# A change to a kernel

A Trainium2 kernel in raw Bass. Each change is traced through the code before it is run; then its result is given, and at the end why.

## The inputs

The reference program's inputs, by name, type and shape:

~~~text
x: float32 [8, 56, 256]
ctx_1024: float32 [8, 1500, 128]
mask_BxS2_bf1: bool [8, 1500]
L0_xattn_Wq: float32 [256, 2048]
L0_xattn_Wk: float32 [128, 2048]
L0_xattn_Wv: float32 [128, 2048]
L0_xattn_Wo: float32 [2048, 256]
L0_xattn_gq: float32 [128]
L0_xattn_gk: float32 [128]
L0_ffn_w_fc: float32 [1024, 256]
L0_ffn_w_proj: float32 [256, 1024]
L1_xattn_Wq: float32 [256, 2048]
L1_xattn_Wk: float32 [128, 1024]
L1_xattn_Wv: float32 [128, 1024]
L1_xattn_Wo: float32 [2048, 256]
L1_ffn_gate_w: float32 [8, 256]
L1_ffn_w_gate: float32 [8, 256, 176]
L1_ffn_w_up: float32 [8, 256, 176]
L1_ffn_w_down: float32 [8, 176, 256]
L1_ffn_sw_gate: float32 [256, 352]
L1_ffn_sw_up: float32 [256, 352]
L1_ffn_sw_down: float32 [352, 256]
~~~

## The kernel

This version passes the check below. Parts that the changes do not touch are left out, as marked.

~~~python
import math
from contextlib import ExitStack
import concourse.bass as bass
from concourse import mybir
ALU = mybir.AluOpType
ACT = mybir.ActivationFunctionType
AX = mybir.AxisListType
F32 = mybir.dt.float32
F16 = mybir.dt.float16
U8 = mybir.dt.uint8
B, SQ, DM = 8, 56, 256
SK, CD = 1500, 128
H, HD = 16, 128
KV1 = 8
KP, KT = 125, 12
NT, TP = 4, 112
TOK = NT * TP
KK = DM // 128
HU = 8
QU = HU * SQ
QJ = QU // TP
NU = B * H // HU
SW = KT * QU
FF = 4 * DM
FO = FF // 128
E, EI = 8, 176
IT = 88
NHT = E * EI // IT
NST = 2 * EI // IT
EXPG = 3
NC = KT // EXPG
CH = EXPG * QU
NSC = 2
SHIFT = 11 * math.log(2.0)
NEG = -1.0e30
def wait(eng, sem, value):
    if isinstance(value, int) and value <= 0:
        return
    eng.wait_ge(sem, value)
def build(nc, x, ctx, mask, Wq0, Wk0, Wv0, Wo0, gq, gk, w_fc, w_proj,
          Wq1, Wk1, Wv1, Wo1, gate_w, w_gate, w_up, w_down, sw_gate, sw_up, sw_down, out):
    with ExitStack() as st:
        def sb(name, shape, dt=F32):
            return st.enter_context(nc.sbuf_tensor(name, shape, dt))
        def ps(name, shape, dt=F32):
            return st.enter_context(nc.psum_tensor(name, shape, dt))
        def sem(name):
            return st.enter_context(nc.semaphore(name))
        ctx_flat = sb("ctx16", [128, B * 2 * KT * CD], F16)[:, :]
        ctx16 = ctx_flat.rearrange("p (b l t c) -> p b l t c", b=B, l=2, t=KT)
        ctxT_flat = sb("ctxT", [128, 2 * B * KT * KP], F16)[:, :]
        ctxT = ctxT_flat.rearrange("p (l b t n) -> p l b t n", l=2, b=B, t=KT)
        S_flat = sb("S", [128, 2 * SW])[:, :]
        S = S_flat.rearrange("p (r n) -> p r n", r=2)
        qk_flat = sb("qk", [128, B * 2 * 2 * QU], F16)[:, :]
        qk = qk_flat.rearrange("p (g b l n) -> p b g l n", b=B, g=2, l=2)
# ... lines 57 to 71 left out
        rden = xn_flat[:, QU:2 * QU]
# ... lines 73 to 79 left out
        shift = sb("shift", [128, 1])
# ... lines 81 to 97 left out
        p_hi = [wbuf[0:KP, SW:SW + CH // 2].bitcast(F16).rearrange("p (t n) -> p t n", t=EXPG),
                xnT[0:KP, :, :].rearrange("p k n -> p (k n)")[:, 0:CH // 2].bitcast(F16)
                .rearrange("p (t n) -> p t n", t=EXPG)]
        def chunk(slot, c):
            return slots[slot][0:KP, c * CH:(c + 1) * CH].rearrange("p (t n) -> p t n", t=EXPG)
        def p_lo(slot, c):
            return slots[slot][0:KP, c * CH:c * CH + CH // 2].bitcast(F16).rearrange("p (t n) -> p t n", t=EXPG)
        def tiles(slot):
            return slots[slot][0:KP].rearrange("p (t n) -> p t n", t=KT)
        def slot_of(l, u):
            return (0, 2)[u % 2] if l == 0 else u % 3
        wq_sb = S0[:, 0:KK * H * HD].rearrange("p (k n) -> p k n", k=KK)
# ... lines 110 to 155 left out
            .rearrange("p (n d) -> p n d", d=DM)
        hT = S_flat[0:IT, 0:(NHT + NST) * TOK] \
            .rearrange("p (n t) -> p n t", t=TOK)
        pk = ps("pk", [128, 2, 1024])
        praw = ps("praw", [128, 2, 512])
        pA = ps("pA", [128, 512])
        pB = ps("pB", [128, 512])
        pA16 = pA[:, :].bitcast(F16)
        pB16 = pB[:, :].bitcast(F16)
        bank = [pk[:, 0, 0:512], pk[:, 0, 512:1024], pk[:, 1, 0:512], pk[:, 1, 512:1024]]
        PV0, DEN0 = pB[:, 0:QU], pA[:, 0:QU]
        def banks1(g):
            return bank[g][:, 0:QU], bank[2 + g][:, 0:QU]
        def fold_bank(l, n):
            return (praw[:, n % 2, :] if l == 0 or n % 4 < 2 else (pA, pB)[n % 2][:, :])[:, 0:TOK]
        ld_x, ld_g, ld_wk, ld_wq, ld_mask = sem("ld_x"), sem("ld_g"), sem("ld_wk"), sem("ld_wq"), sem("ld_mask")
        ld_ctx = [sem(f"ld_ctx{b}") for b in range(B)]
        ld_wvo = [sem(f"ld_wvo{l}") for l in range(2)]
        ld_wo_hi = [sem(f"ld_wo_hi{l}") for l in range(2)]
        ld_ffn, ld_wq1, ld_wk1, ld_moe, ld_wd = sem("ld_ffn"), sem("ld_wq1"), sem("ld_wk1"), sem("ld_moe"), sem("ld_wd")
        idz, consts, chain, pchain = sem("idz"), sem("consts"), sem("chain"), sem("pchain")
        ln_var, ln_rstd, xn_ready, xnT_ps, xnT_ready = (sem("ln_var"), sem("ln_rstd"), sem("xn_ready"),
                                                        sem("xnT_ps"), sem("xnT_ready"))
        ctxT_ps, ctxT_hi, ctxT_lo = sem("ctxT_ps"), sem("ctxT_hi"), sem("ctxT_lo")
        ctx_hi, ctx_lo = sem("ctx_hi"), sem("ctx_lo")
# ... lines 181 to 209 left out
        at = [Attn(0), Attn(1)]
# ... lines 211 to 222 left out
        def _(sp):
# ... lines 224 to 233 left out
            for b in range(2, B):
                wait(sp, ctxT_ps, 3 * (b - 1))
                wait(sp, ctx_lo, b - 1)
                sp.dma_start(stage[0:KP, b % 2], cv[:, b]).then_inc(ld_ctx[b], 16)
            wait(sp, k_ps, NU * KT)
            wait(sp, k_red, NU * KT)
            sp.dma_start(wv_sb, Wv0.rearrange("c (h d) -> c h d", h=H)).then_inc(ld_wvo[0], 16)
            wo0_v = Wo0.rearrange("(h d) n -> d h n", h=H)
            sp.dma_start(wo_lo, wo0_v[:, 0:HU, :]).then_inc(ld_wvo[0], 16)
            wait(sp, at[0].pv, NC * (NU - 1))
            sp.dma_start(wo_hi[0], wo0_v[:, HU:H, :]).then_inc(ld_wo_hi[0], 16)
            wait(sp, at[0].pv, NC * NU)
            sp.dma_start(wfc_sb, w_fc.rearrange("(o p) d -> p o d", p=128)).then_inc(ld_ffn, 16)
            sp.dma_start(wpj_sb, w_proj.rearrange("(o p) d -> p o d", p=128)).then_inc(ld_ffn, 16)
# ... lines 248 to 250 left out
            sp.dma_start(wq_sb, Wq1.rearrange("(k p) n -> p k n", p=128)).then_inc(ld_wq1, 16)
            wait(sp, at[1].pv, NC * (NU - 2))
            sp.dma_start(wv_sb[:, 0:KV1, :], Wv1.rearrange("c (h d) -> c h d", h=KV1)).then_inc(ld_wvo[1], 16)
            wo1_v = Wo1.rearrange("(h d) n -> d h n", h=H)
            sp.dma_start(wo_lo, wo1_v[:, 0:HU, :]).then_inc(ld_wvo[1], 16)
            wait(sp, at[1].pv, NC * (NU - 1))
            sp.dma_start(wo_hi[1], wo1_v[:, HU:H, :]).then_inc(ld_wo_hi[1], 16)
            wait(sp, at[1].raw, NU * KT)
            for e in range(E):
                sp.dma_start(wg_sb[:, e], w_gate[e].rearrange("(k p) i -> p k i", p=128)).then_inc(ld_moe, 16)
# ... lines 261 to 263 left out
            sp.dma_start(gw_sb, gate_w).then_inc(ld_moe, 16)
            wait(sp, at[1].pv, NC * NU)
            sp.dma_start(wd_sb[:, 0:NHT, :], w_down.rearrange("e (a p) d -> p (e a) d", p=IT)).then_inc(ld_wd, 16)
            sp.dma_start(wd_sb[:, NHT:NHT + NST, :], sw_down.rearrange("(a p) d -> p a d", p=IT)).then_inc(ld_wd, 16)
# ... lines 268 to 272 left out
        def _(pool):
# ... lines 274 to 281 left out
            pool.memset(ones16[:, :], 1.0).then_inc(consts, 1)
            pool.memset(shift[:, :], SHIFT).then_inc(consts, 1)
            pool.memset(half_bias[:, B:B + 3, :], 0.0).then_inc(consts, 1)
            pool.wait_ge(consts, 7)
            def ln_pow(n):
                pool.wait_ge(ln_var, n + 1)
                pool.tensor_tensor(lnr[:, :], lnv[:, :], mhalf[0:TP, :].broadcast_to([TP, NT]), ALU.pow).then_inc(ln_rstd, 1)
# ... lines 289 to 295 left out
            def subtract0(u, slot, c):
                pool.tensor_tensor(chunk(slot, c), chunk(slot, c),
                                   msp[:, :].unsqueeze(1).broadcast_to([KP, EXPG, QU]),
                                   ALU.subtract).then_inc(at[0].sub, 1)
            def sum_weights(l, u, slot, c, first):
                a, s = at[l], chunk(slot, c)
                pool.wait_ge(a.exp, NC * u + c + 1)
                steps = (NSC * EXPG - 1) * u
                for t in range(EXPG):
# ... lines 305 to 307 left out
                    if i == 1:
                        if not first:
                            pool.wait_ge(a.pv, NC * u - (0 if l == 0 else NC - 1 - NSC))
                    else:
                        pool.wait_ge(a.dsum, steps + i - 1)
                    pool.tensor_tensor(dacc, s[:, 0, :] if i == 1 else dacc, s[:, t, :], ALU.add).then_inc(a.dsum, 1)
            def low_halves(l, u, slot, c):
                a = at[l]
                pool.wait_ge(a.hi, NC * u + c + 1)
                if c < NSC:
                    pool.wait_ge(a.dsum, (NSC * EXPG - 1) * u + c * EXPG + EXPG - 1)
                pool.tensor_tensor(p_lo(slot, c), chunk(slot, c), p_hi[c % 2], ALU.subtract).then_inc(a.lo, 1)
            def unit0(u, slot, first):
                pool.wait_ge(at[0].msp, u + 1)
                subtract0(u, slot, 0)
                for c in range(NC):
                    if c + 1 < NC:
                        subtract0(u, slot, c + 1)
                    if c < NSC:
                        sum_weights(0, u, slot, c, first)
                    low_halves(0, u, slot, c)
            for g in range(2):
                unit0(g, slot_of(0, g), g == 0)
            with pool.Fori(1, B) as b:
                for g in range(2):
                    unit0(2 * b + g, slot_of(0, g), False)
            pool.wait_ge(at[0].pv, NC * NU)
            pool.wait_ge(mask_ready, 2)
            def mask_context(b):
                for l in range(2):
                    pool.tensor_tensor(ctx16[0:KP, b, l], ctx16[0:KP, b, l],
                                       mask_f[:, b, :].unsqueeze(2).broadcast_to([KP, KT, CD]),
                                       ALU.mult).then_inc(ctx_masked, 1)
# ... lines 341 to 346 left out
            def mask_bias(b, mb):
                pool.tensor_tensor(mbias[:, mb, :], half_bias[:, b, :], half_bias[:, b, :],
                                   ALU.add).then_inc(mbias_ready, 1)
            def unit1(b, g, mb, slot, first=False):
                u = 2 * b + g
                for c in range(NC):
                    if c < NSC:
                        sum_weights(1, u, slot, c, first)
                    low_halves(1, u, slot, c)
                if g == 1:
                    pool.wait_ge(at[1].score, KT * (u + 1))
                    mask_bias(b + 3, mb)
            for b in range(3):
# ... lines 360 to 362 left out
            with pool.Fori(0, 2) as i:
                for k in range(6):
                    unit1(3 * i + 2 + k // 2, k % 2, (2 + k // 2) % 3, slot_of(1, 4 + k))
            pool.wait_ge(at[1].raw, NU * KT)
            pool.memset(tri, 1.0).then_inc(pchain, 1)
            pool.wait_ge(pchain, 1)
# ... lines 369 to 372 left out
        def _(pe):
            def transpose(out_, in_, idn):
                k = in_.shape[0]
                return pe.transpose(out_, in_, idn[0:k, 0:k])
            def stream_T(n, ready, count):
                wait(pe, ready, count)
                for k in range(KK):
                    for j in range(NT):
                        mm = transpose(bank[2 + k][:, j * TP:(j + 1) * TP], xn[:, j, k * 128:(k + 1) * 128], ident)
                    mm.then_inc(xnT_ps, 1)
# ... lines 383 to 390 left out
            def context_T(b):
                pe.wait_ge(ld_ctx[b], 16)
                for q in range(3):
                    n = 3 * b + q
                    wait(pe, ctxT_lo, n - 1)
                    for i in range(4):
                        mm = transpose(praw[:, n % 2, i * KP:(i + 1) * KP], stage[0:KP, b % 2, 4 * q + i, :], ident)
                    mm.then_inc(ctxT_ps, 1)
            stream_T(0, xn_ready, NT)
            def fold(l, g):
                for i in range(HU):
                    n = l * H + g * HU + i
                    wait(pe, qk_lo, n - (1 if l == 0 else 3))
                    h = g * HU + i
                    w = wkT[0][:, h, :] if l == 0 else wkT[1][:, h // 2, :]
                    if l == 0 and i == 0:
                        pe.wait_ge(ctxT_lo, 12 + 12 * g)
                    pe.matmul(fold_bank(l, n), w, qT[l][:, i, :], start=True, stop=True).then_inc(qk_ps, 1)
            def queries(i):
                g, j = i // NT, i % NT
                wait(pe, qn_ready, i - 1)
                for n in range(2):
                    for k in range(KK):
                        mm = pe.matmul(pk[0:TP, i % 2, n * 512:(n + 1) * 512], xnT[:, k, j * TP:(j + 1) * TP],
                                       wq_sb[:, k, g * 1024 + n * 512:g * 1024 + (n + 1) * 512],
                                       start=(k == 0), stop=(k == KK - 1))
                mm.then_inc(q_ps, 1)
# ... lines 418 to 421 left out
            for i in range(2 * NT):
# ... lines 423 to 428 left out
                for n in range(2):
                    m = 2 * i + n
                    wait(pe, qT_ready, m - 1)
                    pt = pA if n == 0 else pB
                    for r in range(4):
                        hh = 4 * n + r
                        mm = transpose(pt[:, r * TP:(r + 1) * TP], qn[:, hh * 128:(hh + 1) * 128], ident)
                    mm.then_inc(qT_ps, 1)
                if i == NT - 1:
                    pe.wait_ge(qT_ready, 2 * NT)
                    fold(0, 0)
            def keys(b, g, before=None):
                u = 2 * b + g
                for t in range(KT):
                    if before:
                        before(t)
                    wait(pe, k_sq, u * KT + t - 1)
                    for n in range(2):
                        o = pk[0:KP, t % 2, n * 512:(n + 1) * 512]
                        c0 = g * 1024 + n * 512
                        for i, (lc, lw) in enumerate(((0, 0), (0, 1), (1, 0))):
                            mm = pe.matmul(o, ctxT[:, lc, b, t, :], wk16[:, lw, c0:c0 + 512],
                                           start=(i == 0), stop=(i == 2))
                    mm.then_inc(k_ps, 1)
            def scores(l, b, g, before=None):
                a, u = at[l], 2 * b + g
                for t in range(KT):
                    if before:
                        before(t)
                    wait(pe, a.score, u * KT + t - 1)
                    for i, (lc, lq) in enumerate(((0, 0), (0, 1), (1, 0))):
                        mm = pe.matmul(praw[0:KP, t % 2, 0:QU], ctxT[:, lc, b, t, :], qk[:, b, g, lq, :],
                                       start=(i == 0), stop=(i == 2))
                    mm.then_inc(a.raw, 1)
            def max_T(l, u):
                a = at[l]
                pe.wait_ge(a.mstep, (KT - 1) * (u + 1))
                for j in range(QJ):
                    mm = transpose(pA[0:TP, j * KP:(j + 1) * KP], macc[:, j * TP:(j + 1) * TP], ident)
                mm.then_inc(a.maccT, 1)
            def max_spread(l, u):
                a = at[l]
                pe.wait_ge(a.mcol, u + 1)
                for j in range(QJ):
                    mm = pe.transpose((pA, pB)[l][0:KP, j * TP:(j + 1) * TP], mcol[:, j:j + 1].broadcast_to([TP, KP]),
                                      ident[0:TP, 0:TP])
                mm.then_inc(a.mbc, 1)
            def weights(l, slot, c, den, stop):
                for t in range(EXPG):
                    pe.matmul(den, ones16[0:KP, :], p_hi[c % 2][:, t, :], start=False, stop=False)
                    mm = pe.matmul(den, ones16[0:KP, :], p_lo(slot, c)[:, t, :], start=False,
                                   stop=stop and t == EXPG - 1)
                return mm
            def attend(l, b, g, slot, c, pv, den, last=False):
                a, u = at[l], 2 * b + g
                if c == 0:
                    wait(pe, a.ac, u - l)
                pe.wait_ge(a.hi, NC * u + c + 1)
                for t in range(EXPG):
                    for lc in range(2):
                        pe.matmul(pv, ctx16[0:KP, b, lc, EXPG * c + t, :], p_hi[c % 2][:, t, :],
                                  start=(c == 0 and t == 0 and lc == 0), stop=False)
                pe.wait_ge(a.lo, NC * u + c + 1)
                for t in range(EXPG):
                    mm = pe.matmul(pv, ctx16[0:KP, b, 0, EXPG * c + t, :], p_lo(slot, c)[:, t, :],
                                   start=False, stop=(c == NC - 1 and t == EXPG - 1))
                if c == (NC - 1 if l == 0 else NSC):
                    if l == 0:
                        wait(pe, a.msp, (NU if last else u + 2))
                    pe.wait_ge(a.dsum, (NSC * EXPG - 1) * (u + 1))
                    pe.matmul(den, ones[0:KP, :], dacc, start=True, stop=False)
                if l == 1 and c >= NSC:
                    mm = weights(l, slot, c, den, c == NC - 1)
                if l == 0 and c == NC - 1:
                    for d in range(NSC, NC):
                        mm = weights(l, slot, d, den, d == NC - 1)
                mm.then_inc(a.pv, 1)
            pe.wait_ge(wk_lo, 1)
            pe.wait_ge(qn_ready, 2 * NT)
            keys(0, 0)
            pe.wait_ge(qT_ready, 4 * NT)
            fold(0, 1)
            pe.wait_ge(qk_lo, H)
            pe.wait_ge(ctx_lo, B)
            def step0(b, g, n):
                u = 2 * b + g
                bp, gp = (b, 0) if g == 1 else (b - 1, 1)
                def in_scores(t):
                    if t == 3 and n != 0:
                        max_spread(0, u - 1)
                    if t == 7 and n not in (0, 1):
                        attend(0, b - 1, g, slot_of(0, g), NC - 1, PV0, DEN0)
                def in_keys(t):
                    if t in (4, 9) and n != 0:
                        attend(0, bp, gp, slot_of(0, gp), t // 5, PV0, DEN0)
                scores(0, b, g, in_scores)
                if n != -1:
                    bn, gn = (b, 1) if g == 0 else (b + 1, 0)
                    keys(bn, gn, in_keys)
                else:
                    in_keys(4)
                    in_keys(9)
                if n != 0:
                    attend(0, bp, gp, slot_of(0, gp), 2, PV0, DEN0)
                    if n != 1:
                        pe.wait_ge(at[0].rden, u - 1)
                max_T(0, u)
            for g in range(2):
                step0(0, g, g)
            with pe.Fori(1, B - 1) as b:
                nc.disable_value_cache = True
                for g in range(2):
                    step0(b, g, None)
                nc.disable_value_cache = False
            step0(B - 1, 0, None)
            step0(B - 1, 1, -1)
            max_spread(0, NU - 1)
            attend(0, B - 1, 0, slot_of(0, 0), NC - 1, PV0, DEN0)
            for c in range(NC):
                if c == NC - 1:
                    pe.wait_ge(at[0].rden, NU - 1)
                attend(0, B - 1, 1, slot_of(0, 1), c, PV0, DEN0, last=True)
            def project(l):
                a = at[l]
                pe.wait_ge(a.ac, NU)
                pe.wait_ge(ld_wvo[l], 32)
                for h in range(H + 1):
                    if h < H:
                        wait(pe, a.oT, h - 1)
                        g, i = h // HU, h % HU
                        w = wv_sb[:, h, :] if l == 0 else wv_sb[:, h // 2, :]
                        pe.matmul(praw[:, h % 2, 0:TOK].rearrange("p (b q) -> p b q", b=B), w,
                                  acT[:, :, g, i * SQ:(i + 1) * SQ],
                                  start=True, stop=True).then_inc(a.oT_ps, 1)
                    if h > 0:
                        pe.wait_ge(a.oT, h)
                        if h == HU + 1:
                            pe.wait_ge(ld_wo_hi[l], 16)
                        w = wo_lo[:, h - 1, :] if h <= HU else wo_hi[l][:, h - 1 - HU, :]
                        for j in range(NT):
                            mm = pe.matmul(bank[j][0:TP, 0:DM], oT[l][:, (h - 1) % 2, j * TP:(j + 1) * TP],
                                           w, start=(h == 1), stop=(h == H))
                        if h == H:
                            mm.then_inc(a.y, 1)
                    if l == 0 and h == HU:
                        pe.wait_ge(wabs, 2)
                        pe.matmul(pA[:, 0:2], ones[:, :], wsum[:, :], start=True, stop=True).then_inc(wsum_ps, 1)
            project(0)
            pe.wait_ge(gam_ready, 1)
# ... lines 578 to 628 left out
            for g in range(2):
                for i in range(HU):
                    m = g * HU + i
                    wait(pe, qT_ready, 16 + m - 1)
                    for k in range(KK):
                        mm = pe.matmul(bank[m % 2][:, 0:TOK], wq_sb[:, k, m * 128:(m + 1) * 128], xnT[:, k, :],
                                       start=(k == 0), stop=(k == KK - 1))
                    mm.then_inc(qT_ps, 1)
# ... lines 637 to 639 left out
            def step1(b, g, slot, n):
                u = 2 * b + g
                def in_scores(t):
                    if t == 2 and n >= 1:
                        max_T(1, u - 1)
                    if t == 5 and n >= 1:
                        if n >= 2:
                            pe.wait_ge(at[1].sub, NC * (u - 1))
                        max_spread(1, u - 1)
                    if t > 0 and t % EXPG == 0 and n >= 2:
                        attend(1, b - 1, g, (slot + 1) % 3, t // EXPG - 1, *banks1(g))
                scores(1, b, g, in_scores)
                if n >= 2:
                    attend(1, b - 1, g, (slot + 1) % 3, NC - 1, *banks1(g))
            for u in range(4):
                step1(u // 2, u % 2, slot_of(1, u), u)
            with pe.Fori(0, 2) as i:
                nc.disable_value_cache = True
                for k in range(6):
                    step1(3 * i + 2 + k // 2, k % 2, slot_of(1, 4 + k), 9)
                nc.disable_value_cache = False
            max_T(1, NU - 1)
            for c in range(NC):
                attend(1, B - 1, 0, slot_of(1, NU - 2), c, *banks1(0))
                if c == 0:
                    pe.wait_ge(at[1].sub, NC * (NU - 1))
                    max_spread(1, NU - 1)
            for c in range(NC):
                attend(1, B - 1, 1, slot_of(1, NU - 1), c, *banks1(1))
            project(1)
            pe.wait_ge(ld_moe, 16 * (2 * E + 3))
            for k in range(KK):
                mm = transpose(pA[:, k * E:(k + 1) * E], gw_sb[:, k * 128:(k + 1) * 128], ident)
# ... lines 673 to 706 left out
        def _(act):
            act.wait_ge(ld_wk, 16)
            act.activation(wk16[:, 0, :], wk_sb, ACT.Copy, scale=16.0).then_inc(wk_hi, 1)
            def context_hi(b):
                for q in range(3):
                    n = 3 * b + q
                    act.wait_ge(ctxT_ps, n + 1)
                    act.activation(ctxT[:, 0, b, 4 * q:4 * q + 4, :].rearrange("p t n -> p (t n)"),
                                   praw[:, n % 2, 0:4 * KP], ACT.Copy).then_inc(ctxT_hi, 1)
            def stream_copy(n):
                for k in range(KK):
                    act.wait_ge(xnT_ps, KK * n + k + 1)
                    act.activation(xnT[:, k, :], bank[2 + k][:, 0:TOK], ACT.Copy).then_inc(xnT_ready, 1)
            stream_copy(0)
            def fold_hi(l, g):
                for i in range(HU):
                    n = l * H + g * HU + i
                    act.wait_ge(qk_ps, n + 1)
                    act.activation(qk[:, :, g, 0, i * SQ:(i + 1) * SQ],
                                   fold_bank(l, n).rearrange("p (b q) -> p b q", b=B),
                                   ACT.Copy).then_inc(qk_hi, 1)
            for g in range(2):
                for j in range(NT):
# ... lines 730 to 735 left out
                    for n in range(2):
                        m = 2 * i + n
                        act.wait_ge(qT_ps, m + 1)
                        if g == 1 and j == 0 and n == 0:
                            act.wait_ge(qk_ps, HU)
                        pt = pA if n == 0 else pB
                        act.activation(qT[0][:, 4 * n:4 * n + 4, j * TP:(j + 1) * TP],
                                       pt[:, 0:4 * TP].rearrange("p (h t) -> p h t", h=4),
                                       ACT.Copy).then_inc(qT_ready, 1)
                if g == 0:
                    fold_hi(0, 0)
            def square(u, t):
                act.wait_ge(k_ps, u * KT + t + 1)
                wait(act, k_red, u * KT + t - 1)
                act.activation(sq[0:KP, t % 2, :], pk[0:KP, t % 2, :], ACT.Square).then_inc(k_sq, 1)
            def exps(l, u, slot, c, first=False):
                a = at[l]
                act.wait_ge(a.sub, u * NC + c + 1)
                act.activation(chunk(slot, c), chunk(slot, c), ACT.Exp, bias=shift[0:KP, :]).then_inc(a.exp, 1)
                if not first or c > 1:
                    act.wait_ge(a.pv, NC * u + (max(0, c - 1) if l == 0 else c - 1))
                act.wait_ge(a.exp, u * NC + c + 1)
                act.activation(p_hi[c % 2], chunk(slot, c), ACT.Copy).then_inc(a.hi, 1)
            def copy_max(u):
                act.wait_ge(at[0].mbc, u + 1)
                act.activation(msp[:, :], pA[0:KP, 0:QU], ACT.Copy).then_inc(at[0].msp, 1)
            def key_r0(u):
                act.wait_ge(k_var, u + 1)
                act.activation(ktmp[:, :, :], ssq[:, :, :], ACT.Ln).then_inc(k_ln, 1)
                act.wait_ge(k_ln, u + 1)
                act.activation(krstd[:, :, :], ktmp[:, :, :], ACT.Exp, scale=-0.5).then_inc(k_r0, 1)
            act.wait_ge(wkT_ps, 4)
            act.wait_ge(wk_lo, 1)
            for t in range(KT):
                square(0, t)
            key_r0(0)
            act.wait_ge(ctx_lo, B)
            fold_hi(0, 1)
            def step0(b, g, n):
                u = 2 * b + g
                def exps0(c):
                    if n != 0:
                        exps(0, u - 1, slot_of(0, 1 - g), c, n == 1)
                if n != 0:
                    copy_max(u - 1)
                exps0(0)
                for t in range(KT):
                    if n != -1:
                        square(u + 1, t)
                    if t in (1, 6, 10):
                        exps0((1, 6, 10).index(t) + 1)
                if n != -1:
                    key_r0(u + 1)
            for g in range(2):
                step0(0, g, g)
            with act.Fori(1, B - 1) as b:
                for g in range(2):
                    step0(b, g, None)
            step0(B - 1, 0, None)
            step0(B - 1, 1, -1)
            copy_max(NU - 1)
            for c in range(NC):
                exps(0, NU - 1, slot_of(0, 1), c)
            def project(l):
                a = at[l]
                for h in range(H):
                    act.wait_ge(a.oT_ps, h + 1)
                    act.activation(oT[l][:, h % 2, :], praw[:, h % 2, 0:TOK], ACT.Copy).then_inc(a.oT, 1)
                    if l == 0 and h in (3, 5):
                        i = (h - 3) // 2
                        act.wait_ge(ld_ffn, 32)
                        wait(act, wabs, i)
                        act.activation(wabs_out, (wfc_sb, wpj_sb)[i].rearrange("p o d -> p (o d)"), ACT.Abs,
                                       accum_out=wsum[:, i:i + 1]).then_inc(wabs, 1)
            project(0)
            for k in range(KK):
                act.wait_ge(xnT_ps, KK + k + 1)
                act.activation(zT[:, 0, k, :], bank[2 + k][:, 0:TOK], ACT.Copy).then_inc(zT_hi, 1)
            act.wait_ge(gam_ready, 1)
            for j in range(NT):
                act.wait_ge(h_ps, j + 1)
                act.activation(hbuf[:, j, :], pk[0:TP, j % 2, :], ACT.Gelu, scale=gam[0:TP, 0:1]).then_inc(h_act, 1)
            for o in range(FO):
                act.wait_ge(hT_ps, o + 1)
                act.activation(hT16[:, 0, o, :], praw[:, o % 2, 0:TOK], ACT.Copy).then_inc(hT_hi, 1)
            for k in range(KK):
                act.wait_ge(xnT_ps, 2 * KK + k + 1)
                act.activation(xnT[:, k, :], bank[2 + k][:, 0:TOK], ACT.Copy).then_inc(xnT_ready, 1)
            for g in range(2):
                for i in range(HU):
                    m = g * HU + i
                    act.wait_ge(qT_ps, 16 + m + 1)
                    if g == 1 and i == 0:
                        act.wait_ge(qk_ps, H + HU)
                    act.activation(qT[1][:, i, :], bank[m % 2][:, 0:TOK], ACT.Copy).then_inc(qT_ready, 1)
                fold_hi(1, g)
            def step1(b, g, mb, slot, n):
                a, u = at[1], 2 * b + g
                if g == 0:
                    act.wait_ge(mbias_ready, b + 1)
                for t in range(KT):
                    if n >= 3 and t % EXPG == 0:
                        act.wait_ge(a.pv, NC * (u - 3) + t // EXPG + 1)
                    act.wait_ge(a.raw, u * KT + t + 1)
                    act.activation(tiles(slot)[:, t, :], praw[0:KP, t % 2, 0:QU], ACT.Identity,
                                   bias=mbias[:, mb, t:t + 1], scale=float(HD) ** -0.5).then_inc(a.score, 1)
                    if t % EXPG == EXPG - 1:
                        c = t // EXPG
                        if c < NC - 1 and n >= 2:
                            exps(1, u - 2, (slot + 1) % 3, c + 1, n == 2)
                        if c == NC - 1 and n >= 1:
                            exps(1, u - 1, (slot + 2) % 3, 0, n == 1)
            for u in range(4):
                step1(u // 2, u % 2, u // 2, slot_of(1, u), u)
            with act.Fori(0, 2) as i:
                for k in range(6):
                    step1(3 * i + 2 + k // 2, k % 2, (2 + k // 2) % 3, slot_of(1, 4 + k), 9)
            for c in range(1, NC):
                exps(1, NU - 2, slot_of(1, NU - 2), c)
            for c in range(NC):
                exps(1, NU - 1, slot_of(1, NU - 1), c)
            project(1)
            for k in range(KK):
                act.wait_ge(xnT_ps, 3 * KK + k + 1)
                act.activation(xnT[:, k, :], bank[2 + k][:, 0:TOK], ACT.Copy).then_inc(xnT_ready, 1)
            act.wait_ge(lg_sub, 1)
            act.activation(ex, lg, ACT.Exp).then_inc(lg_exp, 1)
            for n in range(NHT + NST):
                act.wait_ge(gu_ps, n + 1)
                wait(act, moeh, n - 1)
                act.activation(sil[:, n % 2, :], bank[2 * (n % 2)][0:IT, 0:TOK], ACT.Silu).then_inc(silu, 1)
        @block.vector
        def _(dve):
            links = [0]
            def link(ins):
                links[0] += 1
                ins.then_inc(chain, 1)
                dve.wait_ge(chain, links[0])
# ... lines 874 to 901 left out
            def context_lo(b):
                for q in range(3):
                    n = 3 * b + q
                    dve.wait_ge(ctxT_hi, n + 1)
                    dve.tensor_tensor(ctxT[:, 1, b, 4 * q:4 * q + 4, :].rearrange("p t n -> p (t n)"),
                                      praw[:, n % 2, 0:4 * KP],
                                      ctxT[:, 0, b, 4 * q:4 * q + 4, :].rearrange("p t n -> p (t n)"),
                                      ALU.subtract).then_inc(ctxT_lo, 1)
            def fold_lo(l, g):
                for i in range(HU):
                    n = l * H + g * HU + i
                    dve.wait_ge(qk_hi, n + 1)
                    dve.tensor_tensor(qk[:, :, g, 1, i * SQ:(i + 1) * SQ],
                                      fold_bank(l, n).rearrange("p (b q) -> p b q", b=B),
                                      qk[:, :, g, 0, i * SQ:(i + 1) * SQ], ALU.subtract).then_inc(qk_lo, 1)
            for g in range(2):
                for j in range(NT):
# ... lines 919 to 934 left out
            dve.tensor_scalar(half_bias[:, 0:B, :], mask_f[:, :, :], -NEG / 2, NEG / 2, ALU.mult,
                              ALU.add).then_inc(mask_ready, 1)
            def key_sum(u, t):
                dve.wait_ge(k_sq, u * KT + t + 1)
                dve.tensor_reduce(ssq[:, t, :], sq[0:KP, t % 2, :].rearrange("p (h d) -> p h d", h=HU),
                                  AX.X, ALU.add).then_inc(k_red, 1)
            def key_var(u):
                dve.wait_ge(k_red, KT * (u + 1))
                dve.tensor_scalar(ssq[:, :, :], ssq[:, :, :], 1.0 / 256.0, HD * 1e-5, ALU.mult,
                                  ALU.add).then_inc(k_var, 1)
            def max_step(l, u, slot, t):
                a = at[l]
                s = tiles(slot)
                dve.wait_ge(a.score, u * KT + t + 1)
                if t > 1:
                    dve.wait_ge(a.mstep, u * (KT - 1) + t - 1)
                else:
                    wait(dve, a.maccT, u)
                dve.tensor_tensor(macc[:, :], s[:, 0, :] if t == 1 else macc[:, :], s[:, t, :],
                                  ALU.max).then_inc(a.mstep, 1)
            def max_col(l, u):
                a = at[l]
                dve.wait_ge(a.maccT, u + 1)
                dve.tensor_reduce(mcol[:, :], pA[0:TP, 0:QJ * KP].rearrange("p (j s) -> p j s", j=QJ), AX.X,
                                  ALU.max).then_inc(a.mcol, 1)
            def subtract(l, u, slot, c):
                a = at[l]
                if c == 0:
                    dve.wait_ge(a.mbc, u + 1)
                s = chunk(slot, c)
                dve.tensor_tensor(s, s, pB[0:KP, 0:QU].unsqueeze(1).broadcast_to([KP, EXPG, QU]),
                                  ALU.subtract).then_inc(a.sub, 1)
            def finish(l, b, g, pv, den):
                a, u = at[l], 2 * b + g
                dve.wait_ge(a.pv, NC * (u + 1))
                if isinstance(u, int):
                    wait(dve, a.ac, u)
                dve.reciprocal(rden, den).then_inc(a.rden, 1)
                dve.wait_ge(a.rden, u + 1)
                dve.tensor_tensor(acT[:, b, g, :], pv, rden, ALU.mult).then_inc(a.ac, 1)
            def key_newton(u):
                r0, t, v = krstd[:, :, :], ktmp[:, :, :], ssq[:, :, :]
                dve.wait_ge(k_r0, u + 1)
                dve.scalar_tensor_tensor(out=t, in0=r0, scalar=-0.5, in1=r0, op0=ALU.mult,
                                         op1=ALU.mult).then_inc(k_newton, 1)
                dve.wait_ge(k_newton, 2 * u + 1)
                dve.tensor_tensor(t, t, v, ALU.mult).then_inc(k_newton, 1)
                dve.wait_ge(k_newton, 2 * u + 2)
                dve.scalar_tensor_tensor(out=r0, in0=t, scalar=1.5, in1=r0, op0=ALU.add,
                                         op1=ALU.mult).then_inc(k_rstd, 1)
            for t in range(KT):
                key_sum(0, t)
            key_var(0)
            fold_lo(0, 1)
            key_newton(0)
            def step0(b, g, n):
                a, u = at[0], 2 * b + g
                s = tiles(slot_of(0, g)).rearrange("p t (h q) -> p t h q", h=HU)
                dve.wait_ge(k_rstd, u + 1)
                if n == 0:
                    dve.wait_ge(qT_ps, 4 * NT)
                    dve.wait_ge(qk_ps, H)
                for t in range(KT):
                    if n not in (0, 1) and t % EXPG == 0 and t // EXPG < NC - 1:
                        dve.wait_ge(a.pv, NC * (u - 2) + (t // EXPG + 1 if t // EXPG < NSC else NC))
                    dve.wait_ge(a.raw, u * KT + t + 1)
                    dve.tensor_tensor(s[:, t, :, :], praw[0:KP, t % 2, 0:QU].rearrange("p (h q) -> p h q", h=HU),
                                      krstd[:, t, :].unsqueeze(2).broadcast_to([KP, HU, SQ]),
                                      ALU.mult).then_inc(a.score, 1)
                if n not in (0, 1):
                    finish(0, b - 1, g, PV0, DEN0)
                m = 1
                if n != -1:
                    for t in range(KT):
                        key_sum(u + 1, t)
                        if t in (3, 6, 9):
                            max_step(0, u, slot_of(0, g), m)
                            m += 1
                    key_var(u + 1)
                for t in range(m, KT):
                    max_step(0, u, slot_of(0, g), t)
                if n != -1:
                    key_newton(u + 1)
                max_col(0, u)
            for g in range(2):
                step0(0, g, g)
            with dve.Fori(1, B - 1) as b:
                for g in range(2):
                    step0(b, g, None)
            step0(B - 1, 0, None)
            step0(B - 1, 1, -1)
            for g in range(2):
                finish(0, B - 1, g, PV0, DEN0)
            def residual(l):
                dve.wait_ge(at[l].y, 1)
                for j in range(NT):
                    dve.tensor_tensor(x_sb[:, j, :], bank[j][0:TP, 0:DM], x_sb[:, j, :],
                                      ALU.add).then_inc(at[l].x, 1)
                dve.wait_ge(at[l].x, NT)
            dve.wait_ge(wsum_ps, 1)
            inv = 1.0 / float(FF * DM)
            dve.tensor_scalar(gam[:, :], pA[:, 0:2], inv, None, ALU.mult).then_inc(gam_ready, 1)
            dve.wait_ge(gam_ready, 1)
            dve.tensor_scalar(thr[:, 0, :], gam[:, :], 1e-6, 0.5, ALU.add, ALU.mult)
# ... lines 1039 to 1046 left out
            for q in range(8):
                dve.wait_ge(ternT_ps, q + 1)
                pt = (pA16 if q % 2 == 0 else pB16)[:, 0:512]
                if q < 4:
                    dve.tensor_copy(fcT[:, q // 2, 512 * (q % 2):512 * (q % 2) + 512], pt).then_inc(ternT, 1)
# ... lines 1052 to 1054 left out
            def clip_absmax(src, j, ready):
                dve.tensor_scalar(src[:, j, :], src[:, j, :], amx[:, j:j + 1], namx[:, j:j + 1],
                                  ALU.min, ALU.max).then_inc(ready, 1)
            def absmax(src):
                for j in range(NT):
                    dve.tensor_reduce(amx[:, j:j + 1], src[:, j, :], AX.X, ALU.max)
                    s = dve.tensor_reduce(namx[:, j:j + 1], src[:, j, :], AX.X, ALU.min)
                link(s)
                link(dve.scalar_tensor_tensor(out=namx[:, :], in0=amx[:, :], scalar=-1.0, in1=namx[:, :],
                                              op0=ALU.mult, op1=ALU.min))
                link(dve.tensor_scalar(amx[:, :], namx[:, :], -1.0, None, ALU.mult))
# ... lines 1066 to 1100 left out
            for q in range(2):
                dve.wait_ge(wkT_ps, 5 + q)
                dve.tensor_copy(wkT[1][:, 4 * q:4 * q + 4, :],
                                (pA if q == 0 else pB)[:, :].rearrange("p (h c) -> p h c", h=4)).then_inc(wkT_ready, 1)
            normalise(4, x_sb, xn, 1e-5, xn_ready)
            for g in range(2):
                fold_lo(1, g)
            def step1(b, g, slot, n):
                u = 2 * b + g
                if n >= 2:
                    subtract(1, u - 2, (slot + 1) % 3, NC - 1)
                if n >= 1:
                    max_col(1, u - 1)
                for t in range(1, KT):
                    max_step(1, u, slot, t)
                    if t == 2 and n >= 3:
                        bf, gf = (b - 1, 0) if g == 1 else (b - 2, 1)
                        finish(1, bf, gf, *banks1(gf))
                    if t in (4, 7, 10) and n >= 1:
                        subtract(1, u - 1, (slot + 2) % 3, t // EXPG - 1)
# ... lines 1121 to 1171 left out
_INS = ['x', 'ctx_1024', 'mask_BxS2_bf1', 'L0_xattn_Wq', 'L0_xattn_Wk', 'L0_xattn_Wv', 'L0_xattn_Wo',
# ... lines 1173 to 1175 left out
def kernel(**inputs):
# ... lines 1177 to 1182 left out
    for name in _INS:
# ... lines 1184 to 1187 left out
        args.append(nc.dram_tensor(f"in_{name}_dram", a.shape, _mybir.dt.from_np(a.dtype), kind="ExternalInput").ap())
    out = nc.dram_tensor("out_dram", (B, SQ, DM), F32, kind="ExternalOutput").ap()
# ... lines 1190 to 1193 left out
~~~

## The check

Each version is built for the chip and then run in the instruction-level simulator with its race detector on. The run must end, and the outputs must be finite and agree with the reference within bounds. A version can fail by a data race, a semaphore race, a deadlock, NaN or inf, wrong values, a read of memory that it has not written, or a refusal by the build. The simulator fills memory that was never written with NaN and refuses most reads of bytes that still belong to an earlier tile.

## Change 1, to the kernel above

~~~diff
--- before.py
+++ after.py
@@ -165,7 +165,9 @@
         bank = [pk[:, 0, 0:512], pk[:, 0, 512:1024], pk[:, 1, 0:512], pk[:, 1, 512:1024]]
         PV0, DEN0 = pB[:, 0:QU], pA[:, 0:QU]
         def banks1(g):
-            return bank[g][:, 0:QU], bank[2 + g][:, 0:QU]
+            return bank[g][:, 0:QU], bank[2][:, 0:QU]
+        def raw_bank(l, t):
+            return (praw[:, t % 2, :] if l == 0 else (praw[:, 0, :], praw[:, 1, :], bank[3])[t % 3])[0:KP, 0:QU]
         def fold_bank(l, n):
             return (praw[:, n % 2, :] if l == 0 or n % 4 < 2 else (pA, pB)[n % 2][:, :])[:, 0:TOK]
         ld_x, ld_g, ld_wk, ld_wq, ld_mask = sem("ld_x"), sem("ld_g"), sem("ld_wk"), sem("ld_wq"), sem("ld_mask")
@@ -442,6 +444,7 @@
                 for t in range(KT):
                     if before:
                         before(t)
+                    nc.disable_value_cache = True
                     wait(pe, k_sq, u * KT + t - 1)
                     for n in range(2):
                         o = pk[0:KP, t % 2, n * 512:(n + 1) * 512]
@@ -450,14 +453,15 @@
                             mm = pe.matmul(o, ctxT[:, lc, b, t, :], wk16[:, lw, c0:c0 + 512],
                                            start=(i == 0), stop=(i == 2))
                     mm.then_inc(k_ps, 1)
+                    nc.disable_value_cache = False
             def scores(l, b, g, before=None):
                 a, u = at[l], 2 * b + g
                 for t in range(KT):
                     if before:
                         before(t)
-                    wait(pe, a.score, u * KT + t - 1)
+                    wait(pe, a.score, u * KT + t - (1 if l == 0 else 2))
                     for i, (lc, lq) in enumerate(((0, 0), (0, 1), (1, 0))):
-                        mm = pe.matmul(praw[0:KP, t % 2, 0:QU], ctxT[:, lc, b, t, :], qk[:, b, g, lq, :],
+                        mm = pe.matmul(raw_bank(l, t), ctxT[:, lc, b, t, :], qk[:, b, g, lq, :],
                                        start=(i == 0), stop=(i == 2))
                     mm.then_inc(a.raw, 1)
             def max_T(l, u):
@@ -481,6 +485,7 @@
                 return mm
             def attend(l, b, g, slot, c, pv, den, last=False):
                 a, u = at[l], 2 * b + g
+                nc.disable_value_cache = True
                 if c == 0:
                     wait(pe, a.ac, u - l)
                 pe.wait_ge(a.hi, NC * u + c + 1)
@@ -503,6 +508,7 @@
                     for d in range(NSC, NC):
                         mm = weights(l, slot, d, den, d == NC - 1)
                 mm.then_inc(a.pv, 1)
+                nc.disable_value_cache = False
             pe.wait_ge(wk_lo, 1)
             pe.wait_ge(qn_ready, 2 * NT)
             keys(0, 0)
@@ -514,9 +520,11 @@
                 u = 2 * b + g
                 bp, gp = (b, 0) if g == 1 else (b - 1, 1)
                 def in_scores(t):
-                    if t == 3 and n != 0:
+                    if t == 2 and n != 0:
+                        max_T(0, u - 1)
+                    if t == 4 and n != 0:
                         max_spread(0, u - 1)
-                    if t == 7 and n not in (0, 1):
+                    if t == 8 and n not in (0, 1):
                         attend(0, b - 1, g, slot_of(0, g), NC - 1, PV0, DEN0)
                 def in_keys(t):
                     if t in (4, 9) and n != 0:
@@ -530,23 +538,17 @@
                     in_keys(9)
                 if n != 0:
                     attend(0, bp, gp, slot_of(0, gp), 2, PV0, DEN0)
-                    if n != 1:
-                        pe.wait_ge(at[0].rden, u - 1)
-                max_T(0, u)
             for g in range(2):
                 step0(0, g, g)
             with pe.Fori(1, B - 1) as b:
-                nc.disable_value_cache = True
                 for g in range(2):
                     step0(b, g, None)
-                nc.disable_value_cache = False
             step0(B - 1, 0, None)
             step0(B - 1, 1, -1)
+            max_T(0, NU - 1)
             max_spread(0, NU - 1)
             attend(0, B - 1, 0, slot_of(0, 0), NC - 1, PV0, DEN0)
             for c in range(NC):
-                if c == NC - 1:
-                    pe.wait_ge(at[0].rden, NU - 1)
                 attend(0, B - 1, 1, slot_of(0, 1), c, PV0, DEN0, last=True)
             def project(l):
                 a = at[l]
@@ -654,10 +656,8 @@
             for u in range(4):
                 step1(u // 2, u % 2, slot_of(1, u), u)
             with pe.Fori(0, 2) as i:
-                nc.disable_value_cache = True
                 for k in range(6):
                     step1(3 * i + 2 + k // 2, k % 2, slot_of(1, 4 + k), 9)
-                nc.disable_value_cache = False
             max_T(1, NU - 1)
             for c in range(NC):
                 attend(1, B - 1, 0, slot_of(1, NU - 2), c, *banks1(0))
@@ -748,14 +748,18 @@
                 act.wait_ge(k_ps, u * KT + t + 1)
                 wait(act, k_red, u * KT + t - 1)
                 act.activation(sq[0:KP, t % 2, :], pk[0:KP, t % 2, :], ACT.Square).then_inc(k_sq, 1)
-            def exps(l, u, slot, c, first=False):
+            def exponential(l, u, slot, c):
+                act.wait_ge(at[l].sub, u * NC + c + 1)
+                act.activation(chunk(slot, c), chunk(slot, c), ACT.Exp, bias=shift[0:KP, :]).then_inc(at[l].exp, 1)
+            def high_half(l, u, slot, c, first=False):
                 a = at[l]
-                act.wait_ge(a.sub, u * NC + c + 1)
-                act.activation(chunk(slot, c), chunk(slot, c), ACT.Exp, bias=shift[0:KP, :]).then_inc(a.exp, 1)
                 if not first or c > 1:
                     act.wait_ge(a.pv, NC * u + (max(0, c - 1) if l == 0 else c - 1))
                 act.wait_ge(a.exp, u * NC + c + 1)
                 act.activation(p_hi[c % 2], chunk(slot, c), ACT.Copy).then_inc(a.hi, 1)
+            def exps(l, u, slot, c, first=False):
+                exponential(l, u, slot, c)
+                high_half(l, u, slot, c, first)
             def copy_max(u):
                 act.wait_ge(at[0].mbc, u + 1)
                 act.activation(msp[:, :], pA[0:KP, 0:QU], ACT.Copy).then_inc(at[0].msp, 1)
@@ -782,10 +786,11 @@
                 for t in range(KT):
                     if n != -1:
                         square(u + 1, t)
-                    if t in (1, 6, 10):
-                        exps0((1, 6, 10).index(t) + 1)
+                    if t in (1, 6):
+                        exps0((1, 6).index(t) + 1)
                 if n != -1:
                     key_r0(u + 1)
+                exps0(NC - 1)
             for g in range(2):
                 step0(0, g, g)
             with act.Fori(1, B - 1) as b:
@@ -837,14 +842,15 @@
                     if n >= 3 and t % EXPG == 0:
                         act.wait_ge(a.pv, NC * (u - 3) + t // EXPG + 1)
                     act.wait_ge(a.raw, u * KT + t + 1)
-                    act.activation(tiles(slot)[:, t, :], praw[0:KP, t % 2, 0:QU], ACT.Identity,
+                    act.activation(tiles(slot)[:, t, :], raw_bank(1, t), ACT.Identity,
                                    bias=mbias[:, mb, t:t + 1], scale=float(HD) ** -0.5).then_inc(a.score, 1)
-                    if t % EXPG == EXPG - 1:
-                        c = t // EXPG
-                        if c < NC - 1 and n >= 2:
-                            exps(1, u - 2, (slot + 1) % 3, c + 1, n == 2)
-                        if c == NC - 1 and n >= 1:
-                            exps(1, u - 1, (slot + 2) % 3, 0, n == 1)
+                    c = t // EXPG + 1
+                    v, sv, c = (u - 2, (slot + 1) % 3, c) if c < NC else (u - 1, (slot + 2) % 3, 0)
+                    if n >= (2 if c > 0 else 1):
+                        if t % EXPG == 0:
+                            exponential(1, v, sv, c)
+                        if t % EXPG == 1:
+                            high_half(1, v, sv, c, n == (2 if c > 0 else 1))
             for u in range(4):
                 step1(u // 2, u % 2, u // 2, slot_of(1, u), u)
             with act.Fori(0, 2) as i:
@@ -998,24 +1004,21 @@
                     if n not in (0, 1) and t % EXPG == 0 and t // EXPG < NC - 1:
                         dve.wait_ge(a.pv, NC * (u - 2) + (t // EXPG + 1 if t // EXPG < NSC else NC))
                     dve.wait_ge(a.raw, u * KT + t + 1)
-                    dve.tensor_tensor(s[:, t, :, :], praw[0:KP, t % 2, 0:QU].rearrange("p (h q) -> p h q", h=HU),
+                    dve.tensor_tensor(s[:, t, :, :], raw_bank(0, t).rearrange("p (h q) -> p h q", h=HU),
                                       krstd[:, t, :].unsqueeze(2).broadcast_to([KP, HU, SQ]),
                                       ALU.mult).then_inc(a.score, 1)
+                    if t == 1 and n != 0:
+                        max_col(0, u - 1)
                 if n not in (0, 1):
                     finish(0, b - 1, g, PV0, DEN0)
-                m = 1
+                for t in range(KT):
+                    if n != -1:
+                        key_sum(u + 1, t)
+                    if t > 0:
+                        max_step(0, u, slot_of(0, g), t)
                 if n != -1:
-                    for t in range(KT):
-                        key_sum(u + 1, t)
-                        if t in (3, 6, 9):
-                            max_step(0, u, slot_of(0, g), m)
-                            m += 1
                     key_var(u + 1)
-                for t in range(m, KT):
-                    max_step(0, u, slot_of(0, g), t)
-                if n != -1:
                     key_newton(u + 1)
-                max_col(0, u)
             for g in range(2):
                 step0(0, g, g)
             with dve.Fori(1, B - 1) as b:
@@ -1023,6 +1026,7 @@
                     step0(b, g, None)
             step0(B - 1, 0, None)
             step0(B - 1, 1, -1)
+            max_col(0, NU - 1)
             for g in range(2):
                 finish(0, B - 1, g, PV0, DEN0)
             def residual(l):
~~~

### Trace

1. The hunks, in order.
- `banks1`: the layer 1 denominator becomes `bank[2]` for both `g`. New `raw_bank`: layer 0 rotates two praw banks, layer 1 rotates praw 0, praw 1 and `bank[3]`.
- `keys`: value cache switched off around its body.
- `scores`: `raw_bank` as output; layer 1 waits for `t - 2` instead of `t - 1`.
- `attend`: value cache switched off around its body.
- PE `step0`: `max_T(0, u - 1)` at t=2, `max_spread` at t=4, the last attend at t=8. The tail `max_T` and the `rden` waits are removed; one `max_T` follows the loops.
- PE `step1` loop: cache flags removed.
- ACT: `exps` is split; layer 0's last chunk moves behind `key_r0`; layer 1 issues exponentials at t%3==0 and high halves at t%3==1.
- DVE `step0`: `max_col(0, u-1)` after tile 1, max steps interleaved with key sums, and one `max_col` after the loops.

2. Does the later attend in layer 0 deadlock? DVE tile 6 of unit u waits for `a.pv` at NC*(u-2)+NC, which the attend before t=8 supplies. For u=5 that is pv 16. PE reaches t=7 with score >= 66, meaning tiles 0..5 are done, and none of those needs pv 16. The attend then issues before the t=8 wait for score 67. The cycle does not form.

3. Does `max_col` after tile 1 block PE? In step u, `max_T(0, u-1)` waits for mstep 11*u, all issued in the previous DVE step. PE then issues raw 2 (score count 1) and raw 3 (count 2), both met by tiles 0 and 1, and `max_spread` at t=4 waits for mcol u. DVE emits `max_col` after tile 1 and waits for maccT u, incremented before raw 2. At u=1, a middle u=7 and u=15 the order is the same. Unit 15 has its `max_T` and `max_col` after the loops. Closed by these waits.

4. Is pA safe without the `rden` waits? `max_T(0,u)` runs in step u+1 after mstep 11*(u+1). DVE issues `finish(u-2)` before the max steps of u and waits for rden u-1 in it, so the reciprocal is complete. At the end, `attend` for unit 15 waits for ac 15 at c=0, so unit 14's denominator has been read. The copy of the spread maximum is closed by `wait(pe, a.msp, (NU if last else u + 2))`. For the first transition, `attend` of unit 0 waits for hi 1, which ACT issues after a wait for an exp that depends through Pool on msp 1. pA stays ordered.

5. Does the late exps of chunk 3 in layer 0 hang? Act step u issues hi(u-1,3) after `key_r0(u+1)`; its pv wait NC*(u-1)+2 is met by the attend at keys t=9. PE first needs that half in step u+1 at t=8. DVE's `key_newton(u+1)` waits for k_r0, issued before it. The following `copy_max` overwrites msp after the sub wait for chunk 3. No cycle.

6. Is the three-bank rotation in layer 1 sound? KT=12 is divisible by 3, so tile t follows tile t-3 in the same bank, across units too. Raw tile t of unit u waits for score 12u+t-2, which includes tile t-3. At u=1, t=0 that is count 10, covering tile 9 (bank praw 0). ACT reads through the same `raw_bank(1, t)`. `bank[3]` was unit 1's and every odd unit's denominator before; now no denominator uses it. The output is 448 fp32, within one 512-column bank.

7. ACT's layer 1 order: in step u, exponentials of (u-2, 1..3) go at t=0,3,6 and (u-1,0) at t=9, high halves one tile later. The half of (u-2,2) at t=4 waits for pv 4(u-2)+1, given at PE t=3; (u-2,3) at t=7 waits for +2, given at t=6; (u-1,0) at t=10 waits for 4(u-1)-1, given at t=9. Each is supplied by an attend whose own half is earlier on ACT. No hang.

8. Who protects the shared `bank[2]` in layer 1? Before, units u and u+1 had different denominator banks, and `wait(pe, a.ac, u - l)` at c=0 covers finishes 0..u-2 only. Now unit u writes where unit u-1's denominator lies. The write is `pe.matmul(den, ones[0:KP, :], dacc, start=True, stop=False)` at c==NSC=2. The read is `dve.reciprocal(rden, den)` in `finish(u-1)`.

9. First instance, step 3 (b=1, g=1). PE has `attend(1, 0, 1, ...)`, unit 1, with c=0,1,2 at t=3,6,9. Its c=0 wait is ac >= 0, dropped by `wait`. DVE performs `finish` of unit 0 in its own step 3 at t == 2, since n=3 first satisfies `n >= 3`. Unit 0's denominator is in `bank[2]`, and unit 1's write at PE t=9 is in the same 448 columns.

10. Can another semaphore order them? PE before the write waits for:
- maccT's input mstep 33, from earlier DVE steps.
- mcol 3 and sub 8. DVE step 3 issues `subtract(1, 1, ..., 3)` and `max_col(1, 2)` before its t loop, thus before `finish`.
- hi 7 and lo 7. These need exp 7 and sub 7, from DVE step 2.
- dsum 10, by Pool from exps 5 and 6 and `pv` >= 3. The partly omitted lines of `sum_weights` are not needed for that.
- score 43, from ACT, whose waits up to tile 6 are raw, pv, mbias_ready and sub 8.
None comes after DVE's finish of unit 0. The first later DVE signal is sub 9, after DVE t=4; ACT asks for it only in the exponential at t=9, following raw tile 9, which PE issues after this attend. The chain runs the wrong way.

11. The same holds in the loop: for unit 8, step 10, the c=0 wait is ac >= 7 (units 0..6), while `finish(7)` is at DVE step 10, t=2, and `bank[2]` is rewritten at PE t=9. The PSUM page of the Trainium skill says a TensorE write and a VectorE read in one bank and quadrant can collide without arbitration. Even without overlap, a late reciprocal would read unit 8's sum.

12. Value cache: the register effects of the moved flags cannot be read from the printed lines; the Trainium skill does not say. The arithmetic of the waits is unchanged by them.

13. Weighing: layer 0's moves close on mstep, ac and msp, and the raw rotation closes on score. The shared denominator bank in layer 1 lacks any order between `reciprocal(rden, den)` of one unit and the starting matmul of the next. In usual timing DVE may come first, but nothing enforces it, and a race detector should report it at the first pair, units 0 and 1. A data race on PSUM is the forecast.

Verdict before the run: it fails with a data race (chance of passing: 7 in 100).

### Result

The version failed with a data race.

~~~text
PsumBankConflict: PSUM bank conflict (core 0): PE WRITE(pk) and the earlier DVE READ(pk) both use PSUM bank 2, partitions 0-31, and nothing orders them: the earlier instruction is DVE instruction #939 and engine PE is only synchronized with DVE instructions through #936.
Prior Instruction I-13643 : DVE Reciprocal wait:S[pv1]>=4 out=[dt.float32@xn_set+448:[[1024, 128], [1, 448]]] in=[dt.float32@pk_set+1024:[[2048, 128], [1, 448]]]  update:S[rden1]++1
Current Instruction I-5593 :  PE Matmult wait:S[dsum1]>=10 out=[dt.float32@pk_set+1024:[[2048, 128], [1, 448]]] in=[dt.float32@xn_set:[[1024, 125], [1, 448]], dt.float32@ones_set:[[128, 125], [1, 128]]] start_tensor_calc=True stop_tensor_calc=False tile_size=(128, 128) tile_position=(0, 0) 
~~~

## Trying a fix

Steps 8 to 10 found this fault: the Reciprocal #939 on rden1 reads bank 2, and the Matmult waiting dsum1 >= 10 knows DVE only through #936. Before its starting matmul, unit u needs rden >= u; the c=0 wait would come earlier than necessary.

~~~diff
--- before.py
+++ after.py
@@ -501,4 +501,6 @@
                     if l == 0:
                         wait(pe, a.msp, (NU if last else u + 2))
+                    else:
+                        wait(pe, a.rden, u)
                     pe.wait_ge(a.dsum, (NSC * EXPG - 1) * (u + 1))
                     pe.matmul(den, ones[0:KP, :], dacc, start=True, stop=False)
~~~

Count u covers the reciprocals of units 0 to u-1, so each starting matmul follows the last read of bank 2. In step u+2 that reciprocal needs pv 4u and score of tile 2, both supplied before PE reaches t=9. Unit 15 needs pv 60, given by unit 14. The risks are the omitted DVE tail, where finish(13) likely needs nothing later, and the registers of one more looped wait; both look small. Chance of passing: 86 in 100.

The patched version passed the check.

The run confirms that the one added wait orders the reciprocals before the overwriting matmuls and brings no deadlock, in the simulator and not on a chip. It cures the fault and keeps the change. It gives up letting unit u's starting matmul pass the reciprocal of unit u-1, an overlap that the shared `bank[2]` rules out. No other printed place needs it. The forecast's word on `finish(13)` was a guess at left-out lines.

## Why change 1 failed

The rule, from the PSUM page of the Trainium skill: two engines' accesses to one bank and quadrant must be ordered. Before the change, `bank[2 + g]` alternated, so a denominator bank's previous user was unit u-2, whose finish `wait(pe, a.ac, u - l)` covers. On a chip an overlap raises `PSUM_COLLISION` and can spoil the read, and a late reciprocal reads the next unit's sum.

The trace in hindsight. The forecast was right, and by the real cause.

Two details of step 10 are false. "score 43": before the attend at t=9 the last score wait is that of t=8, 36+8-2 = 42, covering tiles 0..5. "The first later DVE signal is sub 9": after the reciprocal come rden 1, ac 1 and mstep 36 first, none of which PE has waited for at that point. The conclusion stands.

The pass of the patched version supports the closures of steps 2 to 7 and settles the doubt of step 12, in the simulator only and for the hunks together; no run tested one of them alone.

To carry over. When a change makes alternating units share one PSUM bank, recount the writer's wait against the read by the immediately preceding unit, since a wait that covers only units up to u-2 no longer suffices unless another chain of waits orders that read before the write.
